# A change to a kernel

A Trainium2 kernel in raw Bass. Each change is traced through the code before it is run; then its result is given, and at the end why.

## The inputs

The reference program's inputs, by name, type and shape:

~~~text
x: float32 [8, 64, 256]
ctx_1024: float32 [8, 1024, 256]
mask_BxSxS2_ik1: int32 [8, 64, 1024]
L0_xattn_w_q: float32 [256, 256]
L0_xattn_w_k: float32 [256, 256]
L0_xattn_w_v: float32 [256, 256]
L0_xattn_w_o: float32 [256, 256]
L0_xattn_b_q: float32 [256]
L0_xattn_b_k: float32 [256]
L0_xattn_b_v: float32 [256]
L0_xattn_b_o: float32 [256]
L0_attn_log_dt: float32 [256, 1]
L0_attn_inv_w_real: float32 [256, 16]
L0_attn_w_imaginary: float32 [256, 16]
L0_attn_B: float32 [256, 16, 2]
L0_attn_P: float32 [1, 256, 16, 2]
L0_attn_C: float32 [256, 16, 2]
L0_attn_D: float32 [256]
L0_ffn_keys: float32 [16, 256]
L0_ffn_w1: float32 [16, 1024, 256]
L0_ffn_b1: float32 [16, 1024]
L0_ffn_w2: float32 [16, 256, 1024]
L0_ffn_b2: float32 [16, 256]
L0_ffn_rw: float32 [16, 256]
L0_ffn_rb: float32 [16]
L1_xattn_gamma: float32 [256]
L1_xattn_beta: float32 [256]
L1_attn_W_in: float32 [1024, 256]
L1_attn_W_out: float32 [256, 512]
L1_attn_W_sB: float32 [16, 512]
L1_attn_W_sC: float32 [16, 512]
L1_attn_W_sD1: float32 [128, 512]
L1_attn_W_sD2: float32 [512, 128]
L1_attn_conv_w: float32 [512, 1, 4]
L1_attn_conv_b: float32 [512]
L1_attn_A_param: float32 [512, 16]
L1_attn_D_param: float32 [512]
L1_ffn_gate_w: float32 [8, 256]
L1_ffn_wg: float32 [8, 128, 256]
L1_ffn_wu: float32 [8, 128, 256]
L1_ffn_wd: float32 [8, 256, 128]
L1_ffn_sg: float32 [128, 256]
L1_ffn_su: float32 [128, 256]
L1_ffn_sd: float32 [256, 128]
~~~

## The kernel

This version passes the check below. Parts that the changes do not touch are left out, as marked.

~~~python
from contextlib import ExitStack
import concourse.bass as bass
import numpy as np
from concourse import mybir
F32 = mybir.dt.float32
F32R = mybir.dt.float32r
I32 = mybir.dt.int32
ACT = mybir.ActivationFunctionType
ALU = mybir.AluOpType
AX = mybir.AxisListType
P = 128
B, S, D = 8, 64, 256
KEYS = 1024
TOK = B * S
TC = TOK // P
# ... lines 16 to 19 left out
PAIRS, PAIR_W = HPC // 2, 2 * DH
EPS = 1e-5
NSTATE, MODES = 16, 5
E0, TOP0, F0 = 16, 4, 1024
# ... lines 24 to 30 left out
UNITS = FC
OVER = E0 - 1
# ... lines 33 to 39 stand in the diff
LAYERS = 6
Q_BANKS, FIRST_BANKS = (2, 3, 5, 6), (4, 7)
# ... lines 42 to 47 left out
UP_BANKS, DOWN_BANKS, TURN_BANK = (0, 1, 7), (4, 5), 6
# ... lines 49 to 59 left out
TABLE, TABLE_W = columns([
# ... lines 61 to 69 left out
ROWS, ROWS_W = columns([("bv", D), ("bo", D), ("gamma", D), ("beta", D), ("rb", E0)])
def part(tile, layout, name):
    a, b = layout[name]
    return tile[:, a:b]
class Order:
    def __init__(self, eng, sem):
        self.eng, self.sem, self.count = eng, sem, 0
    def mark(self, ins):
        self.count += 1
        ins.then_inc(self.sem, 1)
    def settle(self):
        self.eng.wait_ge(self.sem, self.count)
    def step(self, ins):
        self.mark(ins)
        self.settle()
def over(ap, n, axis):
    ap = ap.unsqueeze(axis)
    shape = list(ap.shape)
    shape[axis] = n
    return ap.broadcast_to(shape)
def build(nc, d, out):
    ctx = ExitStack()
    with ctx:
        names = set()
        def sem(name):
            assert name not in names
            names.add(name)
            return ctx.enter_context(nc.semaphore(name))
# ... lines 98 to 100 left out
        def sb(region, name, shape, dt=F32):
            width = int(np.prod(shape[1:])) * 4
            at = place[region]
            place[region] = at + -(-width // 64) * 64
            assert place[region] <= ends[region], (name, region, place[region] - ends[region])
            return nc.alloc_sbuf_tensor_at(name, shape, dt, offset=at)
        first = sb("common", "first", [P, FIRST_W])
        table = sb("common", "table", [P, TABLE_W])
        later = sb("common", "later", [P, LATER_W])
        rows = sb("common", "rows", [P, ROWS_W])
        b2 = sb("common", "b2", [E0, D])
        X = sb("common", "X", [P, TC, D])
        xn = sb("common", "xn", [P, TC, D])
        xnT = sb("common", "xnT", [P, DC, TOK])
        stats = sb("common", "stats", [P, TC, 6])
        moments = sb("common", "moments", [P, TC, 2])
        vareps = sb("common", "vareps", [P, TC])
        rstd = sb("common", "rstd", [P, TC])
        taps = sb("common", "taps", [P, B, DC])
        key_sum = sb("common", "key_sum", [P, DC, E0])
        key_sq = sb("common", "key_sq", [P, DC, E0])
        stat2 = sb("common", "stat2", [P, TC, 4])
        exp_a = sb("common", "exp_a", [P, CC * NSTATE])
        ident = part(table, TABLE, "ident")
# ... lines 125 to 132 left out
        ctx_raw = sb("phase", "ctx_raw", [P, DC, KEYS])
        w_kv = [[sb("phase", f"w_{n}_{part_of}", [P, DC, D], F32R) for part_of in ("hi", "lo")] for n in "kv"]
        k_stack = sb("phase", "k_stack", [P, STACKS, KEYS], F32R)
        V = sb("phase", "V", [P, KC, D])
        probs = [sb("phase", f"probs{k}", [P, KEYS]) for k in range(2)]
        probsT = [sb("phase", f"probsT{k}", [P, KC, PAIRS, P]) for k in range(DC)]
        q_part = [sb("phase", f"q_{n}", [P, STACKS, TOK], F32R) for n in ("hi", "lo")]
        q_stack = [sb("phase", f"q_stack_{n}", [P, STACKS, 4, S], F32R) for n in ("hi", "lo")]
        negmax_raw = [sb("phase", f"negmax_raw{k}", [P, 1]) for k in range(2)]
        negmax = [sb("phase", f"negmax{k}", [P, 1]) for k in range(2)]
        sums = [sb("phase", f"sums{k}", [P, PAIRS]) for k in range(DC)]
        inv_sums = [sb("phase", f"inv_sums{k}", [P, PAIRS]) for k in range(DC)]
        inv_diag = sb("phase", "inv_diag", [P, PAIRS, P])
        own = sb("phase", "own", [P, 2, S])
        attn = sb("phase", "attn", [P, DC, P])
        s4 = {n: sb("phase", "s4_" + n, [P, DC * NSTATE]) for n in ("wr", "wi", "ew")}
        s4v = sb("phase", "s4_v", [P, 7, DC * NSTATE])
        s4t = sb("phase", "s4_t", [P, DC * NSTATE])
        s4g = [sb("phase", f"s4_g{k}", [P, MODES, DC * NSTATE]) for k in range(6)]
        s4p = sb("phase", "s4_p", [P, 8, MODES * DC, NSTATE])
        s4s = sb("phase", "s4_s", [P, 14, MODES, DC])
        s4dt = sb("phase", "s4_dt", [P, DC])
        s4l = [sb("phase", f"s4_l{k}", [P, B, DC, MODES]) for k in range(2)]
        place["phase"] = top
        conv = [sb("phase", f"conv{k}", [P, DC, TOK]) for k in range(2)]
        raw = staged + [sb("phase", f"raw{k % WB}", [P, EW]) for k in range(3, WB + 1)]
        raw = raw[-1:] + raw[:-1]
        mid = [sb("phase", f"mid{k}", [P, P]) for k in range(HB)]
        xT = [sb("phase", f"xT{k}", [P, DC, P]) for k in range(2)]
        y_tile = [sb("phase", f"y_tile{k}", [P, D]) for k in range(YB)]
        logits = sb("phase", "logits", [P, TC, E0])
        sumsq = sb("phase", "sumsq", [P, TC])
        largest = sb("phase", "largest", [P, TC, 8])
        above = sb("phase", "above", [P, TC, E0])
        tied = sb("phase", "tied", [P, TC, E0])
        more = sb("phase", "more", [P, TC])
        rb = sb("phase", "rb", [P, E0])
        best = sb("phase", "best", [P, TC])
# ... lines 171 to 177 stand in the diff
        shift = sb("phase", "shift", [P, E0])
# ... lines 179 to 198 stand in the diff
        sel = sb("common", "sel", [P, TC, E0])
        passed = sb("common", "passed", [P, E0, TC + 2])
        pos = sb("common", "pos", [P, TC, E0])
        by_tile = sb("common", "by_tile", [P, E0])
        first_row = sb("common", "first_row", [P, E0])
        over_row = sb("common", "over_row", [P, E0])
        restart = sb("common", "restart", [P, TC, E0])
# ... lines 206 to 216 stand in the diff
        ctxT2, ctxN2 = [], []
        for p in range(TC):
            ctxT2.append(sb("phase" if p else "stage", f"ctxT2{p}", [P, 2, DC, KEYS]))
            ctxN2.append(sb("phase" if p else "stage", f"ctxN2{p}", [P, 2, KC, D]))
        probs2 = [sb("phase", f"probs2{k}", [P, KEYS]) for k in range(2)]
        probsT2 = [sb("phase", "probsT20", [P, KC, P])]
        mask += [sb("phase", f"mask{p}", [P, KEYS], I32) for p in range(2, TC)]
        place["phase"] = top
        probsT2.append(sb("phase", "probsT21", [P, KC, P]))
        place["phase"] = top
        place["stage"] = base + STAGE_AT
        Bbc = sb("phase", "Bbc", [P, NSTATE, TOK])
        Cbc = sb("phase", "Cbc", [P, NSTATE, TOK])
        a_pad = sb("phase", "a_pad", [P, CC, B, S + KER - 1])
        aT = sb("phase", "aT", [P, CC, TOK])
        gT = sb("phase", "gT", [P, CC, TOK])
        delta = sb("phase", "delta", [P, CC, TOK])
        drive = sb("phase", "drive", [P, CC, TOK])
        conv_acc = sb("phase", "conv_acc", [P, CC, TOK])
        gated_sum = sb("phase", "gated_sum", [P, TOK])
# ... lines 237 to 242 left out
        wf = [sb("phase", f"wf{k}", [P, 3 * D]) for k in range(FB)]
        place["phase"] = top
        f_hi = [sb("phase", f"f_hi{k}", [P, 3 * D], F32R) for k in range(FB)]
        f_lo = [sb("phase", f"f_lo{k}", [P, 3 * D], F32R) for k in range(FB)]
        x1_hi = sb("phase", "x1_hi", [P, DC, TOK], F32R)
        x1_lo = sb("phase", "x1_lo", [P, DC, TOK], F32R)
        act_f = [sb("phase", f"act_f{k}", [P, TOK]) for k in range(FB)]
        hid_f = [sb("phase", f"hid_f{k}", [P, TOK]) for k in range(FB)]
        hid_hi = [sb("phase", f"hid_hi{k}", [P, TOK], F32R) for k in range(FB)]
        hid_lo = [sb("phase", f"hid_lo{k}", [P, TOK], F32R) for k in range(FB)]
        logits1 = sb("phase", "logits1", [P, TC, ROUTED1])
        above1 = sb("phase", "above1", [P, TC, ROUTED1, ROUTED1])
        tied1 = sb("phase", "tied1", [P, TC, ROUTED1, ROUTED1])
        rank1 = sb("phase", "rank1", [P, TC, ROUTED1])
        best1 = sb("phase", "best1", [P, TC])
        gate1 = sb("phase", "gate1", [P, TC, E1])
        banks = ctx.enter_context(nc.psum_tensor("banks", [P, 8, 512], F32))
        def pb(i):
            return banks[:, i, :] if isinstance(i, int) else banks[:, bass.ds(i, 1), :].rearrange("p a n -> p (a n)")
        def two(i):
            return banks[:, 2 * i:2 * i + 2, :].rearrange("p a n -> p (a n)")
        loaded = {n: sem("loaded_" + n) for n in ("x", "first", "table", "later", "rows", "b2")}
# ... lines 265 to 267 left out
        dve_step, pool_step = sem("dve_step"), sem("pool_step")
        stats_ready, moments_ready, var_ready, rstd_ready, xn_ready = (
            sem(n) for n in ("stats_ready", "moments_ready", "var_ready", "rstd_ready", "xn_ready"))
# ... lines 271 to 281 left out
        out_done, x_updated = sem("out_done"), sem("x_updated")
        s4_norm = sem("s4_norm")
        s4_exp, taps_ready = sem("s4_exp"), sem("taps_ready")
        conv_ready, silu_ready, back_done = sem("conv_ready"), sem("silu_ready"), sem("back_done")
        zeroed, sel_ready, counted, slots_ready, scattered = (
# ... lines 287 to 293 stand in the diff
        gate_turned, gateT_ready, bias_done = (sem(n) for n in ("gate_turned", "gateT_ready", "bias_done"))
        up_done, gelu_done, down_done = sem("up_done"), sem("gelu_done"), sem("down_done")
        mask_loaded = sem("mask_loaded")
        ctxT2_loaded, ctxN2_loaded, wf_loaded = raw_loaded[1:], rows_loaded + [zeroed], [loaded[n] for n in ("x", "first", "table")]
# ... lines 298 to 320 left out
            sem(n) for n in ("hid_hi_ready", "hid_lo_ready", "down1_done", "combined1"))
        def starts(m):
# ... lines 323 to 330 stand in the diff
            return 8 * b + (3 + step - sum(last and step > at for at in NEXT_KEYS_AT))
        block = ctx.enter_context(nc.Block())
        @block.sync
        def _(sp):
            sp.dma_start(X[:], d["x"].rearrange("(c p) n -> p c n", p=P)).then_inc(loaded["x"], 16)
            sp.dma_start(table[:], d["table"]).then_inc(loaded["table"], 16)
            sp.dma_start(first[:], d["first"]).then_inc(loaded["first"], 16)
            sp.dma_start(ctx_raw[:], d["ctxT"][0]).then_inc(ctx_loaded, 16)
            sp.dma_start(rows[:], d["rows"]).then_inc(loaded["rows"], 16)
            sp.dma_start(later[:], d["later"]).then_inc(loaded["later"], 16)
            sp.dma_start(b2[:], d["b2"]).then_inc(loaded["b2"], 16)
            with sp.Fori(0, B - 1) as n:
                sp.wait_ge(ctx_lo_ready, DC * n + DC)
                sp.dma_start(ctx_raw[:], d["ctxT"][bass.ds(n + 1, 1)].rearrange("a p c n -> p (a c) n")).then_inc(ctx_loaded, 16)
            def expert(i):
                if i < E0:
                    of = d["w0"][i]
                else:
                    if i == E0:
                        sp.wait_ge(slots_ready, 2)
                    e = sp.value_load(owner[0:1, i - E0:i - E0 + 1], min_val=0, max_val=E0 - 1)
                    of = d["w0"][bass.ds(e, 1)].rearrange("a p n -> p (a n)")
                sp.dma_start(raw[i % WB][:], of).then_inc(raw_loaded[i % WB], 16)
# ... lines 354 to 356 left out
            def context_N(p):
                sp.dma_start(ctxN2[p][:], d["ctxN"][2 * p:2 * p + 2].rearrange("b p k n -> p b k n"))\
                    .then_inc(ctxN2_loaded[p], 16)
            for k, pieces in enumerate((piece_at(B - 2, VALUES_AT[-1]), 8 * B)):
                sp.wait_ge(proj_done, pieces)
# ... lines 362 to 368 stand in the diff
                expert(i)
            sp.wait_ge(x_updated, 2)
            for m in range(TC):
                sp.dma_start(mask[m][:], d["mask"][m * P:(m + 1) * P]).then_inc(mask_loaded, 16)
# ... lines 373 to 380 stand in the diff
                    expert(i + WB)
# ... lines 382 to 391 stand in the diff
            sp.wait_ge(x_updated, 4)
            for k in range(FB):
                sp.dma_start(wf[k][:], d["w1"][k]).then_inc(wf_loaded[k], 16)
            with sp.Fori(0, E1 // FB - 1) as n:
                for k in range(FB):
                    sp.wait_ge(f_lo_ready, FB * n + (k + 1))
                    sp.dma_start(wf[k][:], d["w1"][bass.ds(FB * n + (FB + k), 1)].rearrange("a p n -> p (a n)"))\
                        .then_inc(wf_loaded[k], 16)
            sp.wait_ge(x_updated, LAYERS)
            sp.dma_start(out.rearrange("(c p) n -> p c n", p=P), X[:]).then_inc(stored, 16)
            sp.wait_ge(stored, 16)
        @block.gpsimd
        def _(pool):
            order = Order(pool, pool_step)
            def rstd_of(k, t):
                pool.wait_ge(var_ready, norm_of(k, t))
                nc.gpsimd.tensor_tensor(rstd[:, t:t + 1], vareps[:, t:t + 1], part(table, TABLE, "minus_half")[:, 0:1], ALU.pow)\
                    .then_inc(rstd_ready, 1)
# ... lines 410 to 430 left out
            def filter_taps():
# ... lines 432 to 460 left out
                pool.sem_inc(s4_norm, 1)
# ... lines 462 to 552 left out
                nc.gpsimd.tensor_tensor(taps[:, 0, :], taps[:, 0, :], part(later, LATER, "D"), add).then_inc(taps_ready, 1)
# ... lines 554 to 583 left out
            pool.wait_ge(x_updated, 1)
            nc.gpsimd.memset(zero[:], 0.0).then_inc(pads_ready, 1)
            keys3 = part(later, LATER, "keys").rearrange("p (c e) -> p c e", c=DC)
            rw3 = part(later, LATER, "rw").rearrange("p (c e) -> p c e", c=DC)
            order.step(nc.gpsimd.tensor_tensor(key_sum[:], keys3, keys3, ALU.add))
            nc.gpsimd.tensor_tensor(key_sum[:], key_sum[:], rw3, ALU.add).then_inc(keys_ready, 1)
            order.step(nc.gpsimd.tensor_tensor(key_sq[:], keys3, keys3, ALU.mult))
# ... lines 591 to 602 stand in the diff
                nc.gpsimd.tensor_scalar(mask[p][:].bitcast(F32), mask[p][:], 0, NEG * 16, ALU.is_equal, ALU.mult)\
                    .then_inc(maskneg_ready, 1)
            def rstd_of_pair(p):
# ... lines 606 to 630 stand in the diff
            pool.wait_ge(x_updated, 4)
            nc.gpsimd.memset(a_pad[:, :, :, 0:KER - 1], 0.0).then_inc(pads_ready, 1)
            def injected(m):
                for g in range(GROUPS):
# ... lines 635 to 642 left out
                    nc.gpsimd.tensor_tensor(inject[g % 2][:], Bbc[:, GS * g:GS * (g + 1), :],
                                            over(drive[:, m, :], GS, 1), ALU.mult).then_inc(inject_ready, 1)
# ... lines 645 to 667 left out
        def _(act):
# ... lines 669 to 671 left out
            def token_high(k, in_banks, to, ready, low_ready):
                for c in range(DC):
                    act.wait_ge(xt_done, 2 * k - 5 + c)
                    nc.scalar.activation(to[:, c, :], pb(in_banks[c]), ACT.Copy).then_inc(ready, 1)
# ... lines 676 to 681 left out
            def key_piece(piece, c, half, bank=4):
                act.wait_ge(proj_done, piece)
                for g in range(2):
                    at = slice(64 * g, 64 * g + 64)
                    nc.scalar.activation(k_stack[at, DC * c + g, half * 512:(half + 1) * 512], pb(bank)[at, :], ACT.Identity,
                                         bias=part(first, FIRST, "bk")[at, c:c + 1]).then_inc(k_hi_ready, 1)
            def batch(b, par, last):
                for i in range(8):
# ... lines 690 to 696 left out
                    nc.scalar.activation(probs[i % 2][:], two(i % 2), ACT.Exp, bias=negmax[i % 2][:], scale=0.25,
                                         accum_out=sums[i // PAIRS][:, i % PAIRS:i % PAIRS + 1]).then_inc(exp_done, 1)
# ... lines 699 to 722 left out
            nc.scalar.activation(s4dt[:], part(later, LATER, "log_dt"), ACT.Exp).then_inc(s4_exp, 1)
            nc.scalar.activation(s4["ew"][:], part(later, LATER, "inv_w"), ACT.Exp).then_inc(s4_exp, 1)
# ... lines 725 to 734 left out
            def take_tokens(p, first, banks):
                act.wait_ge(early_turned, first + p + 1)
                nc.scalar.activation(xnT[:, :, p * P:(p + 1) * P], pb(banks[p])[:, 0:DC * P].rearrange("p (c n) -> p c n", c=DC),
# ... lines 738 to 744 stand in the diff
            b1 = part(later, LATER, "b1")
            for i in range(TILES):
                if i < E0:
                    at = UNITS * i
                else:
                    if i == E0:
                        act.wait_ge(slots_ready, 2)
                    at = act.value_load(owner[0:1, i - E0:i - E0 + 1], min_val=0, max_val=E0 - 1) * UNITS
                for u in range(UNITS):
# ... lines 754 to 757 left out
                    nc.scalar.activation(mid[n % HB][:], pb(UP_BANKS[n % 3])[:, 0:P], ACT.Gelu,
                                         bias=b1[:, bass.ds(at + u, 1)]).then_inc(gelu_done, 1)
# ... lines 760 to 763 left out
            def weights2(p):
                k = p % 2
                act.wait_ge(max2_ready, p + 1)
                nc.scalar.activation(probs2[k][:], probs2[k][:], ACT.Exp, bias=stat2[:, p, 0:1], scale=1.0 / 16,
                                     accum_out=stat2[:, p, 1:2]).then_inc(exp2_done, 1)
            def turned_half(p, half, ready):
                act.wait_ge(turned2, 2 * p + 1 + half)
# ... lines 771 to 787 left out
            nc.scalar.activation(xnT[:, 0, TOK - P:TOK], pb(0)[:, TOK - P:TOK], ACT.Copy).then_inc(xt0_ready, 1)
# ... lines 789 to 793 left out
            for m in range(CC):
                act.wait_ge(ag_done, m + 1)
                nc.scalar.activation(conv_acc[:, m, :], pb(2 + m), ACT.Identity, scale=conv_w[:, m, KER - 1:KER],
                                     bias=part(later, LATER, "conv_b")[:, m:m + 1]).then_inc(first_tap, 1)
# ... lines 798 to 803 left out
            nc.scalar.activation(exp_a[:], part(later, LATER, "a_param"), ACT.Exp, scale=-1.0).then_inc(expa_ready, 1)
# ... lines 805 to 865 left out
            act.wait_ge(x_updated, 5)
# ... lines 867 to 889 left out
        def _(dve):
            order = Order(dve, dve_step)
            def norm_stats(k, t):
                nc.vector.bn_stats(stats[:, t, :], X[:, t, :]).then_inc(stats_ready, 1)
            def norm_moments(k, t):
                dve.wait_ge(stats_ready, norm_of(k, t))
                nc.vector.bn_aggr(moments[:, t, :], stats[:, t, :]).then_inc(moments_ready, 1)
            def norm_variance(k, t):
                dve.wait_ge(moments_ready, norm_of(k, t))
# ... lines 899 to 905 stand in the diff
                    for stage, do in enumerate((norm_stats, norm_moments, norm_variance, norm_tile)):
                        if 0 <= i - stage < TC:
                            do(k, i - stage)
            def norm_begin(k, t):
                norm_stats(k, t)
                norm_moments(k, t)
                norm_variance(k, t)
# ... lines 913 to 915 left out
            def token_low(k, in_banks, high, high_ready, to, ready):
                for c in range(DC):
                    dve.wait_ge(high_ready, c + 1)
                    nc.vector.tensor_tensor(to[:, c, :], pb(in_banks[c]), high[:, c, :].bitcast(F32), ALU.subtract).then_inc(ready, 1)
# ... lines 920 to 923 left out
            dve.wait_ge(loaded["rows"], 16)
            dve.wait_ge(xn_ready, norm_of(1, TC - 1))
            nc.vector.tensor_tensor(X[:], X[:], over(part(rows, ROWS, "bo"), TC, 1), ALU.add).then_inc(tile_added, 1)
# ... lines 927 to 932 left out
            def key_piece(k_piece, c, half, bank=4):
                cols = slice(half * 512, (half + 1) * 512)
                for g in range(2):
                    at, to = slice(64 * g, 64 * g + 64), slice(64 - 64 * g, 128 - 64 * g)
# ... lines 937 to 957 left out
            def gather(b, par, c):
# ... lines 959 to 966 left out
                nc.vector.tensor_reduce(attn[:, c, par * S:(par + 1) * S], own[:].rearrange("p h s -> p s h"),
                                        AX.X, ALU.add).then_inc(attn_ready, 1)
            def add_tile(n):
                dve.wait_ge(out_done, n + 1)
                dve.wait_ge(tile_added, n + 1)
                to = X[:, n, :] if isinstance(n, int) else X[:, bass.ds(n, 1), :].rearrange("p t n -> p (t n)")
                nc.vector.tensor_tensor(to, to, pb(7)[:, 256:512], ALU.add).then_inc(tile_added, 1)
            def batch(b, par, last, tile=None):
                later_one = not (isinstance(b, int) and b == 0)
                for i in range(8):
                    dve.wait_ge(scores_done, 8 * b + (i + 1))
                    nc.vector.tensor_reduce(negmax_raw[i % 2][:], two(i % 2),
                                            AX.X, ALU.max, negate=True).then_inc(raw_max, 1)
# ... lines 980 to 1022 left out
            dve.sem_inc(x_updated, 1)
            dve.wait_ge(x_updated, 1)
            norm_begin(2, TC - 1)
            norm_tile(2, TC - 1)
            transposed(2)
            unit = part(table, TABLE, "ones")
            order.step(nc.vector.tensor_tensor_scan(inc[:], unit, unit, 0.0, ALU.mult, ALU.add))
            order.mark(nc.vector.tensor_scalar(by_tile[:], inc[:, 0:E0], float(P), None, ALU.mult))
# ... lines 1031 to 1037 stand in the diff
            order.mark(nc.vector.memset(restart[:, :, 0:1], 0.0))
            order.mark(nc.vector.memset(afresh[:, :, 0:1], 0.0))
# ... lines 1040 to 1042 left out
            for c in range(DC):
                order.step(nc.vector.tensor_scalar(conv[0][:, c, :], xnT[:, c, :], taps[:, 0, c:c + 1], None, ALU.mult))
                for l in range(1, B):
                    later_cols = conv[0][:, c, l * S:TOK]
                    ins = nc.vector.scalar_tensor_tensor(later_cols, xnT[:, c, 0:TOK - l * S], taps[:, l, c:c + 1],
# ... lines 1048 to 1056 left out
            last.then_inc(x_updated, 1)
# ... lines 1058 to 1073 left out
            def router():
                dve.wait_ge(logits_done, 1)
                order.step(nc.vector.tensor_tensor(rb[:], pb(SQUARE_BANK)[:, 0:E0], part(rows, ROWS, "rb"), ALU.add))
                for t in range(TC):
                    dve.wait_ge(logits_done, t + 2)
                    dve.wait_ge(ssq_ready, t + 1)
# ... lines 1080 to 1095 left out
            def centre():
                nc.vector.tensor_tensor(logits[:], logits[:], over(largest[:, :, 0], E0, 2), ALU.subtract).then_inc(centred, 1)
            def count_within():
                order.step(nc.vector.tensor_tensor_scan(flat(nth[:]), flat(restart[:]), flat(sel[:]), 0.0, ALU.mult, ALU.add))
                order.step(nc.vector.tensor_tensor(nth[:], nth[:], sel[:], ALU.mult))
                order.mark(nc.vector.tensor_tensor(chosen[:], over(nth[:], TOP0, 2),
                                                   over(over(inc[:, 0:TOP0], TC, 1), E0, 3), ALU.is_equal))
            def one_hot(i):
                nc.vector.tensor_tensor(hot[i][:], over(pos[:, :, i], P, 2), over(inc[:], TC, 1), ALU.is_equal).then_inc(sel_ready, 1)
            def place_rows():
                dve.wait_ge(counted, 1)
                found = pb(3)[:, 0:E0 * (TC + 1)].rearrange("p (e t) -> p t e", t=TC + 1)
# ... lines 1108 to 1113 stand in the diff
                order.step(nc.vector.tensor_tensor_scan(extra_sum[:], unit[:, 0:E0], extra[:], 0.0, ALU.mult, ALU.add))
                order.step(nc.vector.tensor_tensor(shift[:], extra_sum[:], extra[:], ALU.subtract))
# ... lines 1116 to 1137 stand in the diff
                    dve.wait_ge(up_done, UNITS * (i - 1))
                nc.vector.tensor_copy(xT[i % 2][:].rearrange("p c n -> p (c n)"), pb(TURN_BANK)[:, 0:DC * P]).then_inc(xT_ready, 1)
# ... lines 1140 to 1147 stand in the diff
            count_within()
            centre()
            order.settle()
            place_rows()
            take_rows(0)
            for i in range(1, HOT):
                one_hot(i)
            owners()
# ... lines 1156 to 1173 stand in the diff
                dve.wait_ge(maskneg_ready, p + 1)
                if p >= 2:
                    dve.wait_ge(turned2, 2 * (p - 1))
                order.step(nc.vector.tensor_tensor(probs2[k][:], two(k), mask[p][:].bitcast(F32), ALU.add))
                order.step(nc.vector.tensor_reduce(stat2[:, p, 0:1], probs2[k][:], AX.X, ALU.max))
                nc.vector.tensor_scalar(stat2[:, p, 0:1], stat2[:, p, 0:1], -1.0 / 16, None, ALU.mult).then_inc(max2_ready, 1)
            def normalise(p):
# ... lines 1181 to 1185 left out
                order.step(nc.vector.bn_aggr(moments[:, p, :], stats[:, p, :]))
                nc.vector.tensor_tensor(stat2[:, p, 2:3], moments[:, p, 1:2], stat2[:, p, 1:2], ALU.add).then_inc(pair_var_ready, 1)
                nc.vector.scalar_tensor_tensor(scaled, raw, moments[:, p, 0:1], part(rows, ROWS, "gamma"),
                                               ALU.subtract, ALU.mult).then_inc(mixed_taken, 1)
# ... lines 1190 to 1201 stand in the diff
                    dve.sem_inc(x_updated, 1)
# ... lines 1203 to 1214 stand in the diff
                normalise(p)
                leave(p)
            dve.wait_ge(xt_done, 6)
            nc.vector.tensor_copy(xnT[:, 1, TOK - P:TOK], pb(1)[:, TOK - P:TOK]).then_inc(xt1_ready, 1)
            conv_w = part(later, LATER, "conv_w").rearrange("p (c k) -> p c k", c=CC)
            for m in range(CC):
# ... lines 1221 to 1223 left out
                for k in range(KER - 1):
                    ins = nc.vector.scalar_tensor_tensor(y, a_pad[:, m, :, k:k + S], conv_w[:, m, k:k + 1], y, ALU.mult, ALU.add)
# ... lines 1226 to 1298 left out
            last.then_inc(x_updated, 1)
            dve.wait_ge(x_updated, 5)
            layer_norm(6)
            dve.sem_inc(gu_free, FB)
            token_low(6, X1_BANKS, x1_hi, x1_hi_ready, x1_lo, x1_lo_ready)
            def centre_logits():
# ... lines 1305 to 1307 left out
                nc.vector.tensor_tensor(logits1[:], raw_logits, over(best1[:], ROUTED1, 2), ALU.subtract).then_inc(centred1, 1)
# ... lines 1309 to 1361 left out
        def _(pe):
            def mm(o, lhsT, rhs, start, stop):
                return nc.tensor.matmul(o, lhsT, rhs, start=start, stop=stop)
# ... lines 1365 to 1495 left out
            for h in range(2):
                for t in (2 * h, 2 * h + 1):
                    for c in range(DC):
                        pe.wait_ge(silu_ready, c + 1)
                        last = nc.tensor.transpose(pb(2 + h)[:, (t % 2) * D + c * P:(t % 2) * D + (c + 1) * P],
                                                   conv[1][:, c, t * P:(t + 1) * P], ident)
                last.then_inc(back_done, 1)
# ... lines 1503 to 1509 stand in the diff
                if i:
# ... lines 1511 to 1523 stand in the diff
                    last = nc.tensor.transpose(pb(TURN_BANK)[:, c * P:(c + 1) * P], x_rows[:, i - HOT, c * P:(c + 1) * P], ident)
                last.then_inc(rows_turned, 1)
# ... lines 1526 to 1536 left out
            def down(n):
                i, u = divmod(n, UNITS)
                pe.wait_ge(gelu_done, n + 1)
                if u == 0 and i >= 2:
                    pe.wait_ge(y_taken, i - 1)
                at = EW // 2 + u * D
                mm(pb(DOWN_BANKS[i % 2])[:, 0:D], mid[n % HB][:], raw[i % WB][:, at:at + D], u == 0, u == UNITS - 1).then_inc(down_done, 1)
            def count_rows():
# ... lines 1545 to 1547 left out
                mm(pb(3)[:, 0:E0 * (TC + 1)], ones, passed[:, :, 0:TC + 1], False, True).then_inc(counted, 1)
            def square_keys():
                pe.wait_ge(x_updated, 2)
# ... lines 1551 to 1570 left out
            for n in range(TILES * UNITS):
                i, u = divmod(n, UNITS)
                if u == 0 and i + 1 < TILES:
                    turn_rows(i + 1)
                if n + 2 < TILES * UNITS:
                    up(n + 2)
                down(n)
# ... lines 1578 to 1584 stand in the diff
                    pe.wait_ge(loaded["b2"], 16)
                    for t in range(TC):
                        last = mm(pb(2 + t // 2)[:, (t % 2) * D:(t % 2 + 1) * D], gateT[:, t, :], b2[:], True, True)
# ... lines 1588 to 1600 left out
            def turn2(p):
                pe.wait_ge(exp2_done, p + 1)
                for half in range(2):
                    if p:
                        pe.wait_ge(right2_ready if half else left2_ready, p)
                    for j in range(KC // 2):
                        kc = half * (KC // 2) + j
# ... lines 1608 to 1614 stand in the diff
                    pe.wait_ge(mixed_taken, p - 1)
                for kc in range(KC):
                    for b in range(2):
                        last = mm(pb(6 + p % 2)[64 * b:64 * b + 64, 0:D], probsT2[p % 2][:, kc, S * b:S * (b + 1)], ctxN2[p][:, b, kc, :],
# ... lines 1619 to 1644 left out
            for m in range(CC):
                project_in(pb(2 + m), m, slice(TOK - P if m < EARLY_IN else 0, TOK)).then_inc(ag_done, 1)
# ... lines 1647 to 1661 left out
            for m in range(CC):
                pe.wait_ge(a_ready, m + 1)
                mm(pb(2 + m), w_sd2[:, m * P:(m + 1) * P], lowT[:], True, True).then_inc(step_done, 1)
# ... lines 1665 to 1688 left out
            def sum_states(m, g):
# ... lines 1690 to 1698 left out
                if g == GROUPS - 1:
                    pe.wait_ge(shown_used, GROUPS * (m + 1))
                    pe.sem_inc(y_ready, 1)
# ... lines 1702 to 1777 left out
def _tables():
# ... lines 1779 to 1798 left out
    beta = -often * np.sin(turn)
# ... lines 1800 to 1857 left out
~~~

## The check

Each version is built for the chip and then run in the instruction-level simulator with its race detector on. The run must end, and the outputs must be finite and agree with the reference within bounds. A version can fail by a data race, a semaphore race, a deadlock, NaN or inf, wrong values, a read of memory that it has not written, or a refusal by the build. The simulator fills memory that was never written with NaN and refuses most reads of bytes that still belong to an earlier tile. The race detector takes semaphore waits and drains, with what follows from them, as order. Queue order serves between TensorE's matmuls and transposes, except in the row-tile case below; on another engine it does not order a compute instruction's write after an earlier compute instruction's read, whatever the distance. It also counts as data races, when nothing orders them, two engines on one PSUM bank and 32-partition quadrant, reads included; two matmuls from different row tiles of one tiling mode into one bank and quadrant; and two Pool instructions in which different Q7 cores both read or both write the same 16 partitions, the cores being counted from each operand's start partition. A wait on an engine's compute instruction covers its earlier compute instructions. Most reads of SBUF or PSUM bytes last written under another tensor's name are refused, padding included.

## Change 1, to the kernel above

~~~diff
--- before.py
+++ after.py
@@ -33,7 +33,8 @@
 TILES = E0 + OVER
 WB, HB, YB = 5, 4, 4
 HOT = 3
-X_PIECES = (HOT, HOT + 4, 16, TILES)
+X_PIECES = (HOT, HOT + 4, E0, TILES)
+XW, Z_PARTS = D + 1 + E0, 13
 GS = 2
 GROUPS = NSTATE // GS
 FB = 3
@@ -171,7 +172,6 @@
         gate = sb("phase", "gate", [P, TC, E0])
         gateT = sb("phase", "gateT", [E0, TC, P])
         nth = sb("phase", "nth", [P, TC, E0])
-        chosen = sb("phase", "chosen", [P, TC, TOP0, E0])
         past = sb("phase", "past", [P, E0, TOP0 - 1])
         extra = sb("phase", "extra", [P, E0])
         extra_sum = sb("phase", "extra_sum", [P, E0])
@@ -179,20 +179,28 @@
         shifted = sb("phase", "shifted", [P, TC, E0])
         slot = sb("phase", "slot", [P, TC, E0])
         slot_f = sb("phase", "slot_f", [P, TC, TOP0])
-        ended = sb("phase", "ended", [1, OVER, E0])
-        owner_f = sb("phase", "owner_f", [1, OVER])
-        gate_of = sb("phase", "gate_of", [P, TC, TOP0, E0])
+        owner_f = sb("phase", "owner_f", [P, OVER])
+        hot_meta = sb("phase", "hot_meta", [P, HOT, 1 + E0])
+        over_gate = sb("phase", "over_gate", [P, OVER])
+        spare = sb("phase", "spare", [P, TILES])
+        token_f = sb("phase", "token_f", [P, TILES])
+        token = sb("phase", "token", [P, TILES], I32)
         assert place["phase"] <= top + 72 * 1024, place["phase"] - top
         place["phase"] = top + 72 * 1024
         aliased = place["phase"]
-        x_rows = sb("phase", "x_rows", [P, TILES - HOT, D])
+        x_rows = sb("phase", "x_rows", [P, TILES - HOT, XW])
         hot = [sb("phase", f"hot{i}", [P, TC, P]) for i in range(HOT)]
+        x_ext = sb("phase", "x_ext", [P, TC, XW])
+        ended = sb("phase", "ended", [P, OVER, E0])
+        owner_hot = sb("phase", "owner_hot", [P, OVER, E0])
+        chosen = sb("phase", "chosen", [P, TC, TOP0, E0])
         place["phase"] = aliased + 16 * 1024
-        y_rows = sb("phase", "y_rows", [P, TC * TOP0, D])
+        x_sum = sb("phase", "x_sum", [P, TC, D])
         place["phase"] = aliased
         squares = sb("phase", "squares", [P, TC, D])
         place["common"], common_end = base, place["common"]
-        zero = sb("common", "zero", [P, TILES * D // 8])
+        zero = sb("common", "zero", [P, TILES * XW // Z_PARTS])
+        here = sb("common", "here", [P, 1])
         inc = sb("common", "inc", [P, P])
         picked = sb("common", "picked", [P, E0, TC + 2])
         afresh = sb("common", "afresh", [P, E0, TC + 2])
@@ -206,11 +214,10 @@
         earlier = sb("common", "earlier", [P, P + 1])
         slots = sb("common", "slots", [P, TC * TOP0], I32)
         owner = sb("common", "owner", [1, OVER], I32)
-        gate_top = sb("common", "gate_top", [P, TC, TOP0])
         assert place["common"] <= base + FIRST_W * 4
         place["common"] = common_end
-        x_slots = nc.dram_tensor("x_slots", (TILES * P, D), F32, kind="Internal").ap()
-        y_slots = nc.dram_tensor("y_slots", (TILES * P, D), F32, kind="Internal").ap()
+        x_slots = nc.dram_tensor("x_slots", (TILES * P, XW), F32, kind="Internal").ap()
+        x_added = nc.dram_tensor("x_added", (TOK + P, D), F32, kind="Internal").ap()
         place["phase"] = top
         place["stage"] = base + STAGE_AT
         mask = [sb("phase", f"mask{k}", [P, KEYS], I32) for k in range(2)]
@@ -287,7 +294,7 @@
             sem(n) for n in ("zeroed", "sel_ready", "counted", "slots_ready", "scattered"))
         rows_turned, xT_ready, y_taken = (sem(n) for n in ("rows_turned", "xT_ready", "y_taken"))
         rows_loaded = [sem(f"rows_loaded{k}") for k in range(len(X_PIECES) - 1)]
-        y_stored = [sem(f"y_stored{k}") for k in range(YB)]
+        y_added = sem("y_added")
         gathered = [sem(f"gathered{t}") for t in range(TC)]
         keys_ready, logits_done, ssq_ready = sem("keys_ready"), sem("logits_done"), sem("ssq_ready")
         centred, gate_exp, gate_ready = sem("centred"), sem("gate_exp"), sem("gate_ready")
@@ -323,8 +330,6 @@
             return delta[:, m, :].rearrange("p (b s) -> p b s", b=B)[:, :, 0:1]
         def raw_loads(k):
             return 16 * len(range(k, TILES, WB))
-        def y_stores(k):
-            return 16 * len(range(k, TILES, YB))
         def norm_of(k, t):
             return TC * (k - 1) + t + 1
         def piece_at(b, step, last=False):
@@ -362,7 +367,10 @@
                 expert(k + 1)
             sp.wait_ge(x_updated, 1)
             sp.wait_ge(pads_ready, 1)
-            sp.dma_start(x_slots.rearrange("(p a) n -> p (a n)", p=P).rearrange("p (k n) -> p k n", k=8), over(zero[:], 8, 1))\
+            sp.dma_start(x_slots.rearrange("(p a) n -> p (a n)", p=P).rearrange("p (k n) -> p k n", k=Z_PARTS), over(zero[:], Z_PARTS, 1))\
+                .then_inc(zeroed, 16)
+            half = (TOK + P) * D // P // 2
+            sp.dma_start(x_added.rearrange("(p a) n -> p (a n)", p=P).rearrange("p (k n) -> p k n", k=2), over(zero[:, 0:half], 2, 1))\
                 .then_inc(zeroed, 16)
             sp.wait_ge(taps_ready, 1)
             for i in (0, 3, 4):
@@ -373,8 +381,11 @@
             sp.wait_ge(down_done, UNITS)
             expert(WB)
             sp.wait_ge(scattered, 16 * TC * TOP0)
+            by_row = x_slots.rearrange("(t p) n -> p t n", p=P)
             for k, (a, b) in enumerate(zip(X_PIECES, X_PIECES[1:])):
-                sp.dma_start(x_rows[:, a - HOT:b - HOT, :], x_slots.rearrange("(t p) n -> p t n", p=P)[:, a:b, :]).then_inc(rows_loaded[k], 16)
+                if k == 1:
+                    sp.dma_start(hot_meta[:], by_row[:, 0:HOT, D:XW]).then_inc(rows_loaded[1], 16)
+                sp.dma_start(x_rows[:, a - HOT:b - HOT, :], by_row[:, a:b, :]).then_inc(rows_loaded[k], 16)
             for i in range(TILES):
                 sp.wait_ge(down_done, UNITS * (i + 1))
                 if i and i + WB < TILES:
@@ -382,10 +393,11 @@
                 if i >= TILES - WB and i < TILES - 1:
                     p, normal = divmod(i - (TILES - WB), 2)
                     (context_N if normal else context_T)(p)
-            sp.wait_ge(gathered[0], 16 * TOP0)
+            sp.wait_ge(y_added, 16 * TILES)
+            for t in range(TC):
+                sp.dma_start(x_sum[:, t, :], x_added[t * P:(t + 1) * P, :]).then_inc(gathered[t], 16)
             context_T(2)
             context_N(2)
-            sp.wait_ge(gathered[1], 16 * TOP0)
             context_T(3)
             sp.wait_ge(x_updated, 3)
             context_N(3)
@@ -591,12 +603,13 @@
             nc.gpsimd.tensor_scalar(key_sq[:], key_sq[:], -1.0, 0.0, ALU.mult, ALU.add).then_inc(keys_ready, 1)
             for t in range(TC):
                 rstd_of(3, t)
-            pool.wait_ge(zeroed, 16)
+            pool.wait_ge(zeroed, 32)
             pool.wait_ge(slots_ready, 1)
+            pool.wait_ge(gate_ready, 1)
             for t in range(TC):
                 for j in range(TOP0):
                     k = TOP0 * t + j
-                    nc.gpsimd.indirect_dma_start(x_slots, bass.IndirectOffsetOnAxis(slots[:, k:k + 1], 0), xn[:, t, :], None)\
+                    nc.gpsimd.indirect_dma_start(x_slots, bass.IndirectOffsetOnAxis(slots[:, k:k + 1], 0), x_ext[:, t, :], None)\
                         .then_inc(scattered, 16)
             def mask_term(p):
                 pool.wait_ge(mask_loaded, 16 * TC)
@@ -606,25 +619,18 @@
                 pool.wait_ge(pair_var_ready, p + 1)
                 nc.gpsimd.tensor_tensor(stat2[:, p, 3:4], stat2[:, p, 2:3], part(table, TABLE, "minus_half")[:, 0:1], ALU.pow)\
                     .then_inc(pair_rstd_ready, 1)
-            def store_tile(i):
+            def add_rows(i):
                 pool.wait_ge(y_taken, i + 1)
-                pool.dma_start(y_slots[i * P:(i + 1) * P, :], y_tile[i % YB][:]).then_inc(y_stored[i % YB], 16)
-            def gather_rows(t):
-                for j in range(TOP0):
-                    k = TOP0 * t + j
-                    nc.gpsimd.indirect_dma_start(y_rows[:, k, :], None, y_slots, bass.IndirectOffsetOnAxis(slots[:, k:k + 1], 0))\
-                        .then_inc(gathered[t], 16)
+                if i:
+                    pool.wait_ge(y_added, 16 * i)
+                nc.gpsimd.indirect_dma_start(x_added, bass.IndirectOffsetOnAxis(token[:, i:i + 1], 0), y_tile[i % YB][:], None,
+                                             compute_op=ALU.add).then_inc(y_added, 16)
             for i in range(TILES):
-                store_tile(i)
+                add_rows(i)
                 if i < TC:
                     mask_term(i)
-            for k in range(YB):
-                pool.wait_ge(y_stored[k], y_stores(k))
-            gather_rows(0)
-            for t in range(1, TC):
-                gather_rows(t)
-                rstd_of(4, t - 1)
-            rstd_of(4, TC - 1)
+            for t in range(TC):
+                rstd_of(4, t)
             for p in range(TC):
                 rstd_of_pair(p)
                 rstd_of(5, p)
@@ -738,7 +744,7 @@
                                      ACT.Copy).then_inc(early_ready, 1)
             for t in range(TC):
                 act.wait_ge(xn_ready, norm_of(3, t))
-                nc.scalar.activation(squares[:, t, :], xn[:, t, :], ACT.Square, accum_out=sumsq[:, t:t + 1]).then_inc(ssq_ready, 1)
+                nc.scalar.activation(squares[:, t, :], x_ext[:, t, 0:D], ACT.Square, accum_out=sumsq[:, t:t + 1]).then_inc(ssq_ready, 1)
                 take_tokens(t, 0, ROUTE_BANKS)
             act.wait_ge(centred, 1)
             nc.scalar.activation(gate[:], logits[:], ACT.Exp).then_inc(gate_exp, 1)
@@ -899,7 +905,8 @@
                 nc.vector.tensor_scalar_add(vareps[:, t:t + 1], moments[:, t, 1:2], EPS).then_inc(var_ready, 1)
             def norm_tile(k, t):
                 dve.wait_ge(rstd_ready, norm_of(k, t))
-                nc.vector.tensor_scalar(xn[:, t, :], X[:, t, :], moments[:, t, 0:1], rstd[:, t:t + 1],
+                to = x_ext[:, t, 0:D] if k == 3 else xn[:, t, :]
+                nc.vector.tensor_scalar(to, X[:, t, :], moments[:, t, 0:1], rstd[:, t:t + 1],
                                         ALU.subtract, ALU.mult).then_inc(xn_ready, 1)
             def layer_norm(k):
                 for i in range(TC + 3):
@@ -1031,7 +1038,11 @@
             order.mark(nc.vector.tensor_scalar(first_row[:], inc[:, 0:E0], float(P), -float(P), ALU.mult, ALU.add))
             order.mark(nc.vector.tensor_scalar(over_row[:], inc[:, 0:E0], -float(P), float(P * E0), ALU.mult, ALU.add))
             order.mark(nc.vector.memset(earlier[:, 0:1], 0.0))
-            order.mark(nc.vector.tensor_tensor_scan(earlier[:, 1:P + 1], unit, ident, 0.0, ALU.mult, ALU.add))
+            order.step(nc.vector.tensor_tensor_scan(earlier[:, 1:P + 1], unit, ident, 0.0, ALU.mult, ALU.add))
+            order.step(nc.vector.tensor_reduce(here[:], earlier[:, 0:P], AX.X, ALU.add))
+            order.step(nc.vector.tensor_scalar(here[:], here[:], -1.0, float(P - 1), ALU.mult, ALU.add))
+            order.step(nc.vector.tensor_scalar(x_ext[:, :, D], inc[:, 0:TC], float(P), -float(TOK + P), ALU.mult, ALU.add))
+            order.mark(nc.vector.tensor_scalar(x_ext[:, :, D], x_ext[:, :, D], here[:], None, ALU.add))
             order.mark(nc.vector.memset(picked[:], 0.0))
             order.mark(nc.vector.memset(restart[:], 1.0))
             order.step(nc.vector.memset(afresh[:], 1.0))
@@ -1108,6 +1119,7 @@
                 before, total = found[:, 0:TC, :], found[:, TC, :]
                 order.step(nc.vector.scalar_tensor_tensor(pos[:], before, 1.0, sel[:], ALU.add, ALU.mult))
                 one_hot(0)
+                gates()
                 order.mark(nc.vector.tensor_tensor(slot[:], before, over(first_row[:], TC, 1), ALU.add))
                 order.step(nc.vector.tensor_tensor(past[:], over(total, TOP0 - 1, 2), over(by_tile[:, 0:TOP0 - 1], E0, 1), ALU.is_gt))
                 order.step(nc.vector.tensor_reduce(extra[:], past[:], AX.X, ALU.add))
@@ -1116,22 +1128,43 @@
                 order.step(nc.vector.scalar_tensor_tensor(shift[:], shift[:], float(P), over_row[:], ALU.mult, ALU.add))
                 order.step(nc.vector.scalar_tensor_tensor(shifted[:], before, float(P), over(shift[:], TC, 1), ALU.is_ge, ALU.mult))
                 order.step(nc.vector.tensor_tensor(slot[:], slot[:], shifted[:], ALU.add))
-                order.step(nc.vector.tensor_tensor(gate_of[:], chosen[:], over(slot[:], TOP0, 2), ALU.mult))
-                order.step(nc.vector.tensor_reduce(slot_f[:], gate_of[:], AX.X, ALU.add))
+                order.step(nc.vector.tensor_tensor(chosen[:], chosen[:], over(slot[:], TOP0, 2), ALU.mult))
+                order.step(nc.vector.tensor_reduce(slot_f[:], chosen[:], AX.X, ALU.add))
                 nc.vector.tensor_copy(slots[:], slot_f[:].rearrange("p t j -> p (t j)")).then_inc(slots_ready, 1)
             def owners():
-                order.step(nc.vector.tensor_tensor(ended[:], over(extra_sum[0:1, :], OVER, 1), over(inc[0:1, 0:OVER], E0, 2), ALU.is_lt))
+                order.step(nc.vector.tensor_tensor(ended[:], over(extra_sum[:], OVER, 1), over(inc[:, 0:OVER], E0, 2), ALU.is_lt))
                 order.step(nc.vector.tensor_reduce(owner_f[:], ended[:], AX.X, ALU.add))
-                nc.vector.tensor_scalar(owner[:], owner_f[:], float(E0 - 1), None, ALU.min).then_inc(slots_ready, 1)
+                order.step(nc.vector.tensor_scalar(owner_f[:], owner_f[:], float(E0 - 1), None, ALU.min))
+                nc.vector.tensor_copy(owner[:], owner_f[0:1, :]).then_inc(slots_ready, 1)
+                order.step(nc.vector.tensor_scalar(owner_f[:], owner_f[:], 1.0, None, ALU.add))
+                order.step(nc.vector.tensor_tensor(owner_hot[:], over(owner_f[:], E0, 2), over(inc[:, 0:E0], OVER, 1), ALU.is_equal))
             def gates():
                 dve.wait_ge(gate_exp, 1)
                 order.step(nc.vector.tensor_tensor(gate[:], gate[:], sel[:], ALU.mult))
                 order.step(nc.vector.tensor_reduce(best[:], gate[:], AX.X, ALU.add))
                 order.step(nc.vector.reciprocal(best[:], best[:]))
-                nc.vector.tensor_tensor(gate[:], gate[:], over(best[:], E0, 2), ALU.mult).then_inc(gate_ready, 1)
-                dve.wait_ge(gate_ready, 1)
-                order.step(nc.vector.tensor_tensor(gate_of[:], chosen[:], over(gate[:], TOP0, 2), ALU.mult))
-                order.step(nc.vector.tensor_reduce(gate_top[:], gate_of[:], AX.X, ALU.add))
+                nc.vector.tensor_tensor(x_ext[:, :, D + 1:XW], gate[:], over(best[:], E0, 2), ALU.mult).then_inc(gate_ready, 1)
+            def tokens_of(tiles, found):
+                order.step(nc.vector.tensor_scalar(spare[:, tiles], found, 0.0, here[:], ALU.is_equal, ALU.mult))
+                order.step(nc.vector.scalar_tensor_tensor(token_f[:, tiles], found, float(TOK), spare[:, tiles], ALU.add, ALU.add))
+                order.step(nc.vector.tensor_copy(token[:, tiles], token_f[:, tiles]))
+            def rows_arrive(k):
+                if k == 1:
+                    dve.wait_ge(rows_loaded[1], 32)
+                    tokens_of(slice(0, HOT), hot_meta[:, :, 0])
+                else:
+                    dve.wait_ge(rows_loaded[k], 16)
+                a, b = X_PIECES[k], X_PIECES[k + 1]
+                tokens_of(slice(a, b), x_rows[:, a - HOT:b - HOT, D])
+                if k == 2:
+                    order.step(nc.vector.tensor_tensor(owner_hot[:], owner_hot[:], x_rows[:, E0 - HOT:TILES - HOT, D + 1:XW], ALU.mult))
+                    order.step(nc.vector.tensor_reduce(over_gate[:], owner_hot[:], AX.X, ALU.add))
+            def gate_at(i):
+                if i < HOT:
+                    return hot_meta[:, i, 1 + i:2 + i]
+                if i < E0:
+                    return x_rows[:, i - HOT, D + 1 + i:D + 2 + i]
+                return over_gate[:, i - E0:i - E0 + 1]
             def take_rows(i):
                 dve.wait_ge(rows_turned, i + 1)
                 if i >= 2:
@@ -1140,8 +1173,15 @@
             def take_tile(i):
                 dve.wait_ge(down_done, UNITS * (i + 1))
                 if i >= YB:
-                    dve.wait_ge(y_stored[i % YB], 16 * (i // YB))
-                nc.vector.tensor_copy(y_tile[i % YB][:], pb(DOWN_BANKS[i % 2])[:, 0:D]).then_inc(y_taken, 1)
+                    dve.wait_ge(y_added, 16 * (i - YB + 1))
+                y, o = y_tile[i % YB][:], pb(DOWN_BANKS[i % 2])[:, 0:D]
+                if i < HOT - 1:
+                    order.mark(nc.vector.tensor_copy(y, o))
+                else:
+                    nc.vector.tensor_scalar(y, o, gate_at(i), None, ALU.mult).then_inc(y_taken, 1)
+            def weigh_tile(i):
+                order.settle()
+                nc.vector.tensor_scalar(y_tile[i][:], y_tile[i][:], gate_at(i), None, ALU.mult).then_inc(y_taken, 1)
             dve.wait_ge(x_updated, 2)
             layer_norm(3)
             router()
@@ -1156,18 +1196,20 @@
             for i in range(TILES):
                 if i + 1 < TILES:
                     take_rows(i + 1)
-                if i == 0:
-                    gates()
+                if i == HOT - 1:
+                    for k in range(len(X_PIECES) - 1):
+                        rows_arrive(k)
+                    for j in range(HOT - 1):
+                        weigh_tile(j)
                 if i == 3:
                     dve.wait_ge(bias_done, 1)
                     order.step(nc.vector.tensor_tensor(
                         X[:], X[:], banks[:, 2:4, :].rearrange("p a (t n) -> p (a t) n", n=D), ALU.add))
                 take_tile(i)
-            def combine(t):
-                dve.wait_ge(gathered[t], 16 * TOP0)
-                for j in range(TOP0):
-                    order.step(nc.vector.scalar_tensor_tensor(X[:, t, :], y_rows[:, TOP0 * t + j, :], gate_top[:, t, j:j + 1],
-                                                              X[:, t, :], ALU.mult, ALU.add))
+            def arrive(t):
+                dve.wait_ge(gathered[t], 16)
+                order.step(nc.vector.tensor_tensor(X[:, t, :], X[:, t, :], x_sum[:, t, :], ALU.add))
+                norm_begin(4, t)
             def greatest(p):
                 k = p % 2
                 dve.wait_ge(scores2_done, p + 1)
@@ -1190,12 +1232,6 @@
                 dve.wait_ge(mixed_taken, p + 1)
                 dve.wait_ge(pair_rstd_ready, p + 1)
                 order.mark(nc.vector.scalar_tensor_tensor(X[:, p, :], scaled, stat2[:, p, 3:4], X[:, p, :], ALU.mult, ALU.add))
-            def arrive(t):
-                combine(t)
-                norm_begin(4, t)
-                norm_tile(4, t)
-                dve.wait_ge(xn_ready, norm_of(4, t))
-                order.mark(nc.vector.tensor_tensor(X[:, t, :], X[:, t, :], part(rows, ROWS, "beta"), ALU.add))
             def leave(p):
                 order.settle()
                 if p == TC - 1:
@@ -1203,12 +1239,15 @@
                 norm_begin(5, p)
                 norm_tile(5, p)
             arrive(0)
-            arrive(1)
+            for t in range(TC):
+                if t + 1 < TC:
+                    arrive(t + 1)
+                norm_tile(4, t)
+            dve.wait_ge(xn_ready, norm_of(4, TC - 1))
+            order.mark(nc.vector.tensor_tensor(X[:], X[:], over(part(rows, ROWS, "beta"), TC, 1), ALU.add))
+            dve.sem_inc(x_updated, 1)
             greatest(0)
-            arrive(2)
             greatest(1)
-            arrive(3)
-            dve.sem_inc(x_updated, 1)
             for p in range(TC):
                 if p + 2 < TC:
                     greatest(p + 2)
@@ -1503,7 +1542,8 @@
             def turn_tokens(k, p, banks):
                 pe.wait_ge(xn_ready, norm_of(k, p))
                 for c in range(DC):
-                    last = nc.tensor.transpose(pb(banks[p])[:, c * P:(c + 1) * P], xn[:, p, c * P:(c + 1) * P], ident)
+                    of = x_ext if k == 3 else xn
+                    last = nc.tensor.transpose(pb(banks[p])[:, c * P:(c + 1) * P], of[:, p, c * P:(c + 1) * P], ident)
                 last.then_inc(early_turned, 1)
             def dispatch(i):
                 pe.wait_ge(sel_ready, i + 3)
@@ -1511,13 +1551,13 @@
                     pe.wait_ge(xT_ready, i)
                 for c in range(DC):
                     for t in range(TC):
-                        last = mm(pb(TURN_BANK)[:, c * P:(c + 1) * P], xn[:, t, c * P:(c + 1) * P], hot[i][:, t, :], t == 0, t == TC - 1)
+                        last = mm(pb(TURN_BANK)[:, c * P:(c + 1) * P], x_ext[:, t, c * P:(c + 1) * P], hot[i][:, t, :], t == 0, t == TC - 1)
                 last.then_inc(rows_turned, 1)
             def turn_rows(i):
                 if i < HOT:
                     return dispatch(i)
                 if i in X_PIECES:
-                    pe.wait_ge(rows_loaded[X_PIECES.index(i)], 16)
+                    pe.wait_ge(rows_loaded[X_PIECES.index(i)], 32 if i == X_PIECES[1] else 16)
                 if i:
                     pe.wait_ge(xT_ready, i)
                 for c in range(DC):
@@ -1578,7 +1618,7 @@
                 if i == 2 and u == 5:
                     pe.wait_ge(gate_ready, 1)
                     for t in range(TC):
-                        last = nc.tensor.transpose(pb(3)[0:E0, t * P:(t + 1) * P], gate[:, t, :], ident)
+                        last = nc.tensor.transpose(pb(3)[0:E0, t * P:(t + 1) * P], x_ext[:, t, D + 1:XW], ident)
                     last.then_inc(gate_turned, 1)
                 if i == 3 and u == 2:
                     pe.wait_ge(gateT_ready, 1)
@@ -1608,7 +1648,7 @@
                         last = nc.tensor.transpose(pb(4 + half)[:, j * P:(j + 1) * P], probs2[p % 2][:, kc * P:(kc + 1) * P], ident)
                     last.then_inc(turned2, 1)
             def mix2(p):
-                pe.wait_ge(ctxN2_loaded[p], 32)
+                pe.wait_ge(ctxN2_loaded[p], 48 if p % 2 else 32)
                 pe.wait_ge(left2_ready, p + 1)
                 pe.wait_ge(right2_ready, p + 1)
                 if p >= 2:
~~~

### Trace

1. Hunks in order.
- Constants: `XW = 273`, `Z_PARTS = 13`, `X_PIECES = (3, 7, 16, 31)`.
- Phase buffers: `chosen`, `ended` and the new `owner_hot` and `x_ext` go above `aliased`. `hot_meta`, `over_gate`, `spare`, `token_f`, `token` are new; `owner_f` becomes [P, 15]; `x_sum` replaces `y_rows`.
- Common and DRAM: `zero` resized, `here` added, `gate_top` gone; `x_slots` gets 273 columns, `x_added` (640 rows) replaces `y_slots`.
- Semaphores: `y_added` replaces `y_stored`; `zeroed` rises by 32, `rows_loaded[1]` by 32, `gathered[t]` by 16.
- SP: two zero fills, a `hot_meta` load, `x_sum` loads.
- Pool: scatters `x_ext` after `gate_ready`, then scatter-adds `y_tile` by `token`.
- ACT and PE read `x_ext` in layer 3.
- DVE: `here`, column D, early `gates()`, in-place `chosen`, a longer `owners()`, `tokens_of`, `rows_arrive`, `weigh_tile`, a new `arrive`.
- PE: waits of 32 on `rows_loaded[1]` and 48 in `mix2` for odd p.

2. Do the zero fills cover their tensors? `x_slots` has 31*273 = 8463 elements per partition, which is 13*651, and `zero` is [P, 651]. `x_added` has 640*256/128 = 1280, which is 2*640, and 640 is within 651. Pool waits `zeroed` for 32, the sum of both fills. Closed.

3. Do the buffers fit and stay apart? Below 72 KiB: conv 8192, three raw 49152, mid 2048, xT 2048 and y_tile 4096 make 65536; the small tiles add about 5440, so 70976 of 73728. From `aliased` (73728): x_rows 30592, hot 6144, x_ext 4416, ended 960, owner_hot 960, chosen 1024, ending at 117824. `mask[2]` starts at 8192 + 6*16384 + 8192 + 4096 = 118784, so the masks loaded early do not touch `chosen`. `x_sum` lies over x_rows at 90112, and its load waits `y_added` 16*31. In common, `zero` falls from 3968 to 2624 bytes, while `here` replaces the size of `gate_top`.

4. The early writes of `x_ext[:, :, D]` land where the layer-1 layout puts S4 scratch (near 111488 and on). Pool's `filter_taps` uses that scratch. The place of its call relative to the layer-2 `rstd_of` is left out. No finding is drawn from it.

5. Are the token indices right? `earlier[p, c]` is 1 for c > p, so the reduction gives 127-p and `here` becomes p. Column D is 128*(t+1) - 640 + p = 128t + p - 512, between -512 and -1, never zero. A filled row gives `found + 512` = 128t + p; an empty row gives 512 + p. All lie in 0..639, and inside one tile they are distinct, as the Trainium skill's DMA page requires of a scatter with accumulate. Empty rows carry gate 0 from the zero fill. Closed.

6. Do accumulating DMAs overlap? `add_rows(i)` waits `y_added` for 16*i, so one is in flight. For i=4, `take_tile` waits 16, meaning add 0 is complete, before reusing `y_tile[0]`; for i=30 it waits 432, meaning add 26. The DMA page's warning about two accumulates on the same bytes is met.

7. Does the delayed `y_taken` deadlock? PE at tile 2, u=0 issues `turn_rows(3)`, then `up`, then `down(16)`, which waits `y_taken` for 1. DVE at i=2 runs `take_rows(3)` (`rows_turned` 4 is already issued; `up_done` 16 is met), then `rows_arrive`. SP's row loads need `scattered` and `down_done` for tile 0 only. Then `weigh_tile(0)` and `weigh_tile(1)` raise `y_taken` to 2, before `take_tile(2)`. No cycle.

8. Early `gate_ready` and bank 3: could PE transpose gates into `pb(3)` while DVE still reads `before`? PE does so at i == 2, u == 5, after `dispatch(1)` waited `sel_ready` for 4. The pre-increment pattern puts `one_hot(1)` at 4, and it follows `place_rows()` on DVE. Closed by `pe.wait_ge(sel_ready, i + 3)`.

9. Counts in `mix2`: `ctxN2_loaded` is rows_loaded[0..2] plus `zeroed`. Totals with the context load are 32, 48, 32, 48, matching `48 if p % 2 else 32`. The context increments come after `down_done` of late tiles or `x_updated` 3, so no earlier wait can meet them.

10. `owners()`, instruction by instruction:
- `order.step(... tensor_scalar(owner_f[:], owner_f[:], float(E0 - 1), None, ALU.min))`: marked and settled.
- `nc.vector.tensor_copy(owner[:], owner_f[0:1, :]).then_inc(slots_ready, 1)`: reads partition 0 of `owner_f`, 15 floats. It increments only `slots_ready`, not `dve_step`.
- `order.step(nc.vector.tensor_scalar(owner_f[:], owner_f[:], 1.0, None, ALU.add))`: writes all of `owner_f`, partition 0 included.

Does anything order that write after the copy's read? `order.step` issues its instruction first and waits afterwards. The wait before the copy was for the clamp only. DVE does not wait on `slots_ready` between the two. The stated check says that, outside TensorE, queue order does not order a compute instruction's write after an earlier compute instruction's read, whatever the distance. The same 60 bytes of partition 0 are read and then overwritten with no wait or drain between. In the old body the copy's counterpart (`ALU.min` into `owner`) was the last user of `owner_f`, so the hazard is new. It is followed to a data race on `owner_f`, with no branch that avoids it.

11. Remaining places. `chosen` in place is stepped before its reduction. The second reading of `owner_f` in `owner_hot` follows a step. `weigh_tile` settles the marked copy before scaling in place. `arrive` steps its add before the statistics read X, and the beta add waits `xn_ready` for the last layer-4 tile. The new pointer scalars `here`, `gate_at` and `over_gate` are [P, 1] in SBUF, and each is settled or DMA-waited before use.

12. Weighing. Indices, counts, space and the delayed `y_taken` hold; the S4 overlap depends on left-out lines. The one definite fault is the in-place increment of `owner_f` beside the unwaited copy to `owner`. It occurs on every run, as both instructions are unconditional and adjacent. Values would probably be right, but the detector should refuse it as a write after read on VectorE. Forecast: a data race.

Verdict before the run: it fails with a data race (chance of passing: 7 in 100).

### Result

The version failed with a data race.

~~~text
RaceCondition: Single-core race (core 0)
WRITE(owner_f_147) without proper synchronization with prior op READ(owner_f_147) which is DVE instruction #491, but this WRITE is only synchronized with DVE instructions through #490.
Prior Instruction I-4592 : DVE TensorCopy wait:S[dve_step]>=65 out=[dt.int32@owner_177_set:[[15, 1], [1, 15]]] in=[dt.float32@owner_f_147_set:[[15, 1], [1, 15]]]  update:S[slots_ready]++1
Current Instruction I-4593 : DVE TensorScalarPtr out=[dt.float32@owner_f_147_set:[[15, 128], [1, 15]]] in=[dt.float32@owner_f_147_set:[[15, 128], [1, 15]], 1] op0=AluOpType.add reverse0=False op1=AluOpType.bypass reverse1=False apply_transpose=False is_tensor_scalar_addr=False is_scalar_tensor_tensor=False is_tensor_tensor_scan=False negate_second_output=False  update:S[dve_step]++1
~~~

## Trying a fix

Step 10 found this fault. I-4592 is the copy of `owner_f_147` into `owner_177`, which raises only `slots_ready`; I-4593 is the add of 1.0 over all 128 partitions. Its order reaches DVE #490, while the copy is #491. The add can wait for the copy's own completion count.

~~~diff
--- before.py
+++ after.py
@@ -1137,4 +1137,5 @@
                 order.step(nc.vector.tensor_scalar(owner_f[:], owner_f[:], float(E0 - 1), None, ALU.min))
                 nc.vector.tensor_copy(owner[:], owner_f[0:1, :]).then_inc(slots_ready, 1)
+                dve.wait_ge(slots_ready, 2)
                 order.step(nc.vector.tensor_scalar(owner_f[:], owner_f[:], 1.0, None, ALU.add))
                 order.step(nc.vector.tensor_tensor(owner_hot[:], over(owner_f[:], E0, 2), over(inc[:, 0:E0], OVER, 1), ALU.is_equal))
~~~

The slot copy raises `slots_ready` to 1 and the owner copy to 2, so the new wait covers the read before the in-place add. Both increments come from DVE instructions already issued, so the wait cannot deadlock, and no count or space changes. The other in-place updates in the changed lines are stepped or settled. The main risk is a later fault that the first one hid, such as in the scatter-add, the row metadata or the reused regions. Chance of passing: 79 in 100.

The patched version passed the check.

The run confirms that DVE's wait for `slots_ready` at 2 covers the copy's read, and that no second fault lay behind it in the check; the patched version was not run on a chip. The patch cures the fault. It gives up no part of the change.

## Why change 1 failed

The deciding rule is the check's, and the message bears it out: outside TensorE, queue order does not order a compute instruction's write after an earlier compute instruction's read. Before the change nothing wrote `owner_f` after its last reader, so these lines needed no wait.

Whether a chip would show wrong data here was not run. The Trainium skill's VectorE page measures stale data from a missing wait for a same-engine read-after-write, whereas this pair is a write after a read. Its TensorE page calls the ACT and DVE queues strict FIFO.

The trace in hindsight. The forecast was right, and step 10 decided it.

Step 11 is imprecise where it lists `over_gate` among scalars that "are [P, 1] in SBUF": the buffer is [P, OVER], that is [P, 15], and the [P, 1] operand is its slice in `gate_at`.

Recounts hold: 13*651 = 8463, 2*640 = 1280, 16*27 = 432.

Step 4 rested on left-out lines. The pass of the patched version settles that doubt for the check, since it keeps `x_ext` and its early column write.

To carry over. When a change adds a write to a tile after a reader on the same engine, and that engine is not TensorE, check that a wait or a drain, with what follows from it, covers that reader before the write is issued; a step wrapped round the write itself waits too late.
